# Output projection and second layer norm re-pipelined across the engines, with buffer moves and early staging of the first feed-forward weight slice

A Trainium2 kernel in raw Bass, reviewed for correctness before it was run.

## The reference

~~~python
import numpy as np
import jax
import jax.numpy as jnp
def _softmax(x, axis=-1):
    return jax.nn.softmax(x, axis=axis)
def _gelu(x):
    return jax.nn.gelu(x, approximate=True)
def _silu(x):
    return jax.nn.silu(x)
def _sigmoid(x):
    return jax.nn.sigmoid(x)
def _layernorm(x, axis=-1, eps=1e-05):
    m = jnp.mean(x, axis=axis, keepdims=True)
    v = jnp.var(x, axis=axis, keepdims=True)
    return (x - m) / jnp.sqrt(v + eps)
def _scatter_add(tgt, idx, src, axis=0):
    return tgt.at[idx].add(src)
def _segment_sum(src, seg, n):
    return jax.ops.segment_sum(src, seg, n)
kernel_name = 'mk_adaln_d1_jaxref_r4_6ecfae'
def setup_inputs(seed: int=0):
    np.random.seed(seed)
    _w = jnp.asarray
    def _L0_attn_setup():
        import jax, jax.numpy as jnp
        import numpy as np
        D_MODEL = 512
        NUM_HEADS = 16
        THETA = 10000.0
        def _rope(t, cos, sin):
            x_even = t[..., 0::2]
            x_odd = t[..., 1::2]
            rot = jnp.stack((-x_odd, x_even), axis=-1).reshape(t.shape)
            return t * cos + rot * sin
        key = jax.random.key(seed)
        ks = jax.random.split(key, 5)
        bs, S, d = (4, 512, D_MODEL)
        std = (2.0 / (d + d)) ** 0.5
        x = jax.random.normal(ks[0], (bs, S, d), dtype=jnp.float32)
        wq = jax.random.normal(ks[1], (d, d), dtype=jnp.float32) * std
        wk = jax.random.normal(ks[2], (d, d), dtype=jnp.float32) * std
        wv = jax.random.normal(ks[3], (d, d), dtype=jnp.float32) * std
        wo = jax.random.normal(ks[4], (d, d), dtype=jnp.float32) * std
        return {'x': x, 'wq': wq, 'wk': wk, 'wv': wv, 'wo': wo}
    _L0_attn_in = _L0_attn_setup()
    def _L0_ffn_setup():
        import jax, jax.numpy as jnp
        import numpy as np
        DIM_IN = 512
        DIM_HIDDEN = 2048
        key = jax.random.key(seed)
        k_x, k_g, k_u, k_d = jax.random.split(key, 4)
        s_in = 1.0 / np.sqrt(DIM_IN)
        s_hid = 1.0 / np.sqrt(DIM_HIDDEN)
        x = jax.random.normal(k_x, (4, 512, DIM_IN), dtype=jnp.float32)
        w_gate = jax.random.uniform(k_g, (DIM_HIDDEN, DIM_IN), jnp.float32, -s_in, s_in)
        w_up = jax.random.uniform(k_u, (DIM_HIDDEN, DIM_IN), jnp.float32, -s_in, s_in)
        w_down = jax.random.uniform(k_d, (DIM_IN, DIM_HIDDEN), jnp.float32, -s_hid, s_hid)
        return {'x': x, 'w_gate': w_gate, 'w_up': w_up, 'w_down': w_down}
    _L0_ffn_in = _L0_ffn_setup()
    _L0_c = _w((lambda *s: np.random.randn(*s).astype(np.float32) * 0.05)(2, 512))
    _L0_wmod = _w((lambda *s: np.random.randn(*s).astype(np.float32) * 0.05)(512, 6 * 512) * 512 ** (-0.5))
    _d = {'L0_attn_x': _L0_attn_in['x'], 'L0_attn_wq': _L0_attn_in['wq'], 'L0_attn_wk': _L0_attn_in['wk'], 'L0_attn_wv': _L0_attn_in['wv'], 'L0_attn_wo': _L0_attn_in['wo'], 'L0_ffn_w_gate': _L0_ffn_in['w_gate'], 'L0_ffn_w_up': _L0_ffn_in['w_up'], 'L0_ffn_w_down': _L0_ffn_in['w_down'], 'L0_c': _L0_c, 'L0_wmod': _L0_wmod}
    _x0 = _d['L0_attn_x']
    _d['L0_attn_x'] = jax.random.normal(jax.random.fold_in(jax.random.key(seed), 1), (2, 1024, 512), dtype=_x0.dtype)
    del _x0
    return _d
def reference(L0_attn_x, L0_attn_wq, L0_attn_wk, L0_attn_wv, L0_attn_wo, L0_ffn_w_gate, L0_ffn_w_up, L0_ffn_w_down, L0_c, L0_wmod):
    def _L0_attn_ref(x, wq, wk, wv, wo):
        import jax, jax.numpy as jnp
        import numpy as np
        D_MODEL = 512
        NUM_HEADS = 16
        THETA = 10000.0
        def _rope(t, cos, sin):
            x_even = t[..., 0::2]
            x_odd = t[..., 1::2]
            rot = jnp.stack((-x_odd, x_even), axis=-1).reshape(t.shape)
            return t * cos + rot * sin
        bs, S, d = x.shape
        H = NUM_HEADS
        dk = d // H
        q = (x @ wq.T).reshape(bs, S, H, dk).transpose(0, 2, 1, 3)
        k = (x @ wk.T).reshape(bs, S, H, dk).transpose(0, 2, 1, 3)
        v = (x @ wv.T).reshape(bs, S, H, dk).transpose(0, 2, 1, 3)
        half = dk // 2
        inv_freq = THETA ** (-2.0 * jnp.arange(half, dtype=jnp.float32) / dk)
        pos = jnp.arange(S, dtype=jnp.float32)
        ang = pos[:, None] * inv_freq[None, :]
        cos = jnp.repeat(jnp.cos(ang), 2, axis=-1)
        sin = jnp.repeat(jnp.sin(ang), 2, axis=-1)
        q = _rope(q, cos, sin)
        k = _rope(k, cos, sin)
        scale = 1.0 / jnp.sqrt(jnp.asarray(dk, dtype=x.dtype))
        attn = jnp.einsum('bhqd,bhkd->bhqk', q, k) * scale
        causal = jnp.tril(jnp.ones((S, S), dtype=bool))
        attn = jnp.where(causal, attn, -jnp.inf)
        probs = jax.nn.softmax(attn, axis=-1)
        out = jnp.einsum('bhqk,bhkd->bhqd', probs, v)
        out = out.transpose(0, 2, 1, 3).reshape(bs, S, d)
        return out @ wo.T
    def _L0_ffn_ref(x, w_gate, w_up, w_down):
        import jax, jax.numpy as jnp
        import numpy as np
        DIM_IN = 512
        DIM_HIDDEN = 2048
        gate = jnp.einsum('bsd,hd->bsh', x, w_gate)
        up = jnp.einsum('bsd,hd->bsh', x, w_up)
        gated = jax.nn.silu(gate) * up
        return jnp.einsum('bsh,dh->bsd', gated, w_down)
    x = L0_attn_x
    mod = (_silu(L0_c) @ L0_wmod).reshape(L0_c.shape[0], 6, 1, -1)
    sa, ca, ga, sb, cb, gb = (mod[:, 0], mod[:, 1], mod[:, 2], mod[:, 3], mod[:, 4], mod[:, 5])
    ga = (2 * (ga >= 0) - 1) * jnp.maximum(jnp.abs(ga), 0.25)
    gb = (2 * (gb >= 0) - 1) * jnp.maximum(jnp.abs(gb), 0.25)
    h = _layernorm(x, axis=-1) * (1 + ca) + sa
    x = x + ga * _L0_attn_ref(h, L0_attn_wq, L0_attn_wk, L0_attn_wv, L0_attn_wo)
    h = _layernorm(x, axis=-1) * (1 + cb) + sb
    x = x + gb * _L0_ffn_ref(h, L0_ffn_w_gate, L0_ffn_w_up, L0_ffn_w_down)
    return x
_drawn_inputs = setup_inputs
def setup_inputs(seed=0):
    import zlib
    import numpy as np
    out = dict(_drawn_inputs(seed))
    spreads = {}
    factors = {}
    for name, (base, spread) in spreads.items():
        noise = np.random.default_rng([zlib.crc32(name.encode()), seed]).standard_normal(out[name].shape)
        drawn = base * np.exp(spread * noise) if base else spread * noise
        out[name] = jnp.asarray(drawn.astype(out[name].dtype))
    for name, factor in factors.items():
        out[name] = (out[name] * factor).astype(out[name].dtype)
    return out
~~~

## The kernel before

This version passed the check below.

Parts that the change does not touch are left out, as marked.

~~~python
from contextlib import ExitStack
import numpy as np
import concourse.bass as bass
from concourse import mybir
B, S, D, H, HID = 2, 1024, 512, 16, 2048
DH = D // H
P = 128
NF = D // P
NI = S // P
NT = B * NI
HC = 256
NJ = HID // HC
NM = HC // P
TC = 512
NC = B * S // TC
TPC = TC // P
EPS = 1e-5
GATE_MIN = 0.25
MASKED = -3e38
F32, F32R, BF16 = mybir.dt.float32, mybir.dt.float32r, mybir.dt.bfloat16
ALU, ACT, AX = mybir.AluOpType, mybir.ActivationFunctionType, mybir.AxisListType
KB = 1024
R1, R2, R3, R4, R5 = 0, 64 * KB, 96 * KB, 128 * KB, 192 * KB + 128
UNITS = B * H
MAX_PIECES = [(i, k0, min(TC, (i + 1) * P - k0)) for i in range(NI) for k0 in range(0, (i + 1) * P, TC)]
NMP = len(MAX_PIECES)
SPLIT_TILES = TC // P
EXP_PIECES = [[(0, 0, 512)], [(1, 128, 384), (3, 384, 128)], [(0, 512, 512)], [(2, 256, 256), (6, 768, 256)],
# ... lines 29 to 32 left out
HALF_DONE = ((3, 2), (8, 7))
NEP = len(EXP_PIECES)
NTB = 3
assert NEP % NTB == 0 and NMP % 2 == 0
AHEAD = 3
LATE = 6
BEFORE = {6: [("m", 1)], 7: [("fill", 1)], 8: [("fill", 2)], 0: [("fill", 3)], 2: [("turn", 0)]}
AFTER = {5: [("m", 0)], 6: [("fill", 0)]}
MAX_AT = {7: (0, 1), 8: (2, 3), 0: (4, 5), 1: (6, 7), 2: (8, 9), 3: (10, 11)}
M_AT = (5, 6)
SPLIT_AT = 4
HIGH_AT = 1
OUT_AT = 3
EVAC_AT = (5, 1)
FILL_ORDER = (0, 2, 1, 3)
def adaln_block(nc, x, c_t, wmod_a, wmod_b, wqkv, wo, wffn, cos, sin, out):
    ctx = ExitStack()
    with ctx:
# ... lines 51 to 85 left out
        assert base + at <= nc.sbuf_usable_end
        qk_raw = sb("qk_raw", H * 2 * NT * DH, F32, R1)
        wmod_a_sb = sb("wmod_a_sb", 4 * NF * D, F32, R1)
        wqkv_st = sb("wqkv_st", 3 * NF * D, F32, R1 + 32 * KB)
        v_raw = sb("v_raw", H * NT * DH, F32, R2)
        wmod_b_sb = sb("wmod_b_sb", 2 * NF * D, F32, R3)
        x_t = [sb(f"x_t{u}", D, F32, R3 + (16 + 2 * u) * KB) for u in range(2)]
        gate_rep = sb("gate_rep", 2 * NF * B * P, F32, R3 + 20 * KB)
        h1 = [sb(f"h1_{u}", D, F32, R3 + (28 + 2 * u) * KB) for u in range(2)]
# ... lines 95 to 104 left out
        VH = 2 * DH + 1
        VB = (NI * VH * 4 + 31) // 32 * 32
        v_head = [sb(f"v_head{u}", NI * VH, F32R, R4 + 60 * KB + u * VB) for u in range(2)]
        assert R4 + 60 * KB + 2 * VB <= R5
        o_cols = sb("o_cols", S, F32, R4 + 56 * KB)
        rope_a = sb("rope_a", 2 * NI * DH, F32, R4 + 50 * KB)
        rope_b = sb("rope_b", 2 * NI * DH, F32, R4 + 52 * KB)
        roped = sb("roped", 2 * NI * DH, F32, R4 + 54 * KB)
        wo_st = sb("wo_st", NF * D, F32, R4)
        o_all = sb("o_all", NT * D, F32, R3)
        wo_gated = sb("wo_gated", NF * D, F32, R1)
        o_tile = [sb(f"o_tile{u}", D, F32, R1 + (16 + 2 * u) * KB) for u in range(2)]
        o_hi = [sb(f"o_hi{u}", D, F32R, R1 + (20 + 2 * u) * KB) for u in range(2)]
        o_lo = [sb(f"o_lo{u}", D, F32R, R1 + (24 + 2 * u) * KB) for u in range(2)]
        xn2 = [sb(f"xn2_{u}", D, F32, R1 + (28 + 2 * u) * KB) for u in range(2)]
        h2 = [sb(f"h2_{u}", D, F32, R1 + (8 + 2 * u) * KB) for u in range(2)]
        wo_hi = [sb(f"wo_hi{b}", NF * D, F32R, R1 + (32 + 16 * b) * KB) for b in range(B)]
        wo_lo = [sb(f"wo_lo{b}", NF * D, F32R, R1 + (40 + 16 * b) * KB) for b in range(B)]
        x_res = sb("x_res", NT * D, F32, R2)
        h2_hi = sb("h2_hi", NF * B * S, F32R, R4)
        h2_lo = sb("h2_lo", NF * B * S, F32R, R4 + 32 * KB)
        GU, DN = 2 * NF * HC, NM * D
        w_gu_hi = [sb(f"w_gu_hi{v}", GU, F32R, R1 + 32 * v * KB) for v in range(2)]
        w_gu_lo = [sb(f"w_gu_lo{v}", GU, F32R, R1 + (32 * v + 8) * KB) for v in range(2)]
        w_dn_hi = [sb(f"w_dn_hi{v}", B * DN, F32R, R1 + (32 * v + 16) * KB) for v in range(2)]
        w_dn_lo = [sb(f"w_dn_lo{v}", B * DN, F32R, R1 + (32 * v + 24) * KB) for v in range(2)]
        wffn_st = sb("wffn_st", GU + DN, F32, R3)
        hidden = sb("hidden", NM * TC, F32, R3 + 12 * KB)
        hid_hi = [sb(f"hid_hi{v}", NM * TC, F32R, R3 + (16 + 8 * v) * KB) for v in range(2)]
        hid_lo = [sb(f"hid_lo{v}", NM * TC, F32R, R3 + (20 + 8 * v) * KB) for v in range(2)]
        dn_gated = sb("dn_gated", DN, F32, R5 + 1 * KB + 512)
        assert dn_gated.shape[1] * 4 <= 4 * KB
        wide = [ctx.enter_context(nc.psum_tensor(f"wide{k}", [P, 1024], F32)) for k in range(2)]
        bank = [ctx.enter_context(nc.psum_tensor(f"bank{k}", [P, 512], F32)) for k in range(4)]
        st_bank = [wide[0][:, 0:TC], wide[0][:, TC:2 * TC], wide[1][:, 0:TC]]
        turned = wide[1][:, TC:2 * TC]
        def sem(name):
            return ctx.enter_context(nc.semaphore(name))
# ... lines 143 to 175 left out
        block = ctx.enter_context(nc.Block())
        def after(eng, semaphore, count):
            if isinstance(count, int) and count <= 0:
                return
            eng.wait_ge(semaphore, count)
        def apart(eng):
            eng.sem_inc(apart_marks, 1)
        x_rows = x.rearrange("(t p) d -> t p d", p=P)
# ... lines 184 to 187 left out
        SA, CA, SB, CB = range(4)
        @block.sync
        def _(sp):
            for u in range(B):
                sp.dma_start(x_t[u][:, :], x_rows[u * NI]).then_inc(x_in[u], 16)
            sp.dma_start(c_sb[:, :], c_t[:, :]).then_inc(c_in, 16)
            sp.dma_start(wmod_a_sb[:, :], wmod_a[:, :]).then_inc(wmod_a_in, 16)
            sp.dma_start(cos_sb[:, :], cos[:, :]).then_inc(rope_in, 16)
            sp.dma_start(sin_sb[:, :], sin[:, :]).then_inc(rope_in, 16)
            sp.dma_start(wmod_b_sb[:, :], wmod_b[:, :]).then_inc(wmod_b_in, 16)
            with sp.Fori(1, NI) as i:
                for u in range(B):
                    sp.wait_ge(xn_done, 2 * i + u - 1)
                    sp.dma_start(x_t[u][:, :], x[bass.ds((i + u * NI) * P, P), :]).then_inc(x_in[u], 16)
            sp.wait_ge(qk_filled, 4 * (UNITS - 1))
            sp.dma_start(wo_st[:, :], wo[:, :]).then_inc(wo_in, 16)
            sp.wait_ge(v_staged, UNITS)
            for b in range(B):
                sp.dma_start(x_res[:, b * NI * D:(b + 1) * NI * D].rearrange("p (t d) -> p t d", d=D),
                             x[b * S:(b + 1) * S, :].rearrange("(t p) d -> p t d", p=P)).then_inc(xr_in, 16)
            sp.wait_ge(o_staged, NT)
            sp.dma_start(wffn_st[:, :], wffn[0:P, :]).then_inc(wffn_in, 16)
            with sp.Fori(1, NJ) as j:
                sp.wait_ge(wffn_read, j)
                sp.dma_start(wffn_st[:, :], wffn[bass.ds(j * P, P), :]).then_inc(wffn_in, 16)
            for c in range(NC):
                sp.wait_ge(res_done, NT + ((NJ - 1) * NC + c + 1) * TPC)
                sp.dma_start(out_rows[c],
                             x_res[:, c * TPC * D:(c + 1) * TPC * D].rearrange("p (t d) -> p t d", d=D)
                             ).then_inc(stored, 16)
            sp.wait_ge(stored, 16 * NC)
        @block.tensor
        def _(pe):
            def mod_columns(ps, w, kinds, done):
                for kk in range(kinds):
                    for ch in range(NF):
                        for f in range(NF):
                            o = (kk * NF + ch) * B
                            w0 = (kk * NF + f) * D + ch * P
                            last = nc.tensor.matmul(ps[:, o:o + B], w[:, w0:w0 + P], silu_c[:, f * B:(f + 1) * B],
                                                    start=(f == 0), stop=(f == NF - 1))
                last.then_inc(done, 1)
            pe.wait_ge(silu_done, 1)
            pe.wait_ge(wmod_a_in, 16)
            mod_columns(bank[3], wmod_a_sb, 4, mod_mm)
            def transpose_xn(i, u):
                pe.wait_ge(xn_done, 2 * i + u + 1)
                after(pe, h_done, 2 * i + u - 1)
                for f in range(NF):
                    last = nc.tensor.transpose(bank[u][:, f * P:(f + 1) * P], xn1[u][:, f * P:(f + 1) * P], ident[:, :])
                last.then_inc(xn_t, 1)
            def project(i, u):
                pe.wait_ge(hi_done, 2 * i + u + 1)
                pe.wait_ge(lo_done, 2 * i + u + 1)
                for w, (ps, done, read) in enumerate((
# ... lines 243 to 247 left out
                    for a, ww in ((h1_hi, wqkv_hi), (h1_hi, wqkv_lo), (h1_lo, wqkv_hi)):
                        for f in range(NF):
# ... lines 250 to 252 left out
                            n += 1
                    last.then_inc(done, 1)
            pe.wait_ge(consts, 5)
            transpose_xn(0, 0)
# ... lines 257 to 270 left out
            pe.wait_ge(wmod_b_in, 16)
            pe.wait_ge(v_out, NT)
            mod_columns(bank[2], wmod_b_sb, 2, gate_mm)
            pe.wait_ge(q_out, NT)
            pe.wait_ge(k_out, NT)
            pe.wait_ge(gate_rep_done, 1)
            for g in range(2 * B):
                kind, b = divmod(g, B)
                for f in range(NF):
                    r = ((kind * NF + f) * B + b) * P
                    last = nc.tensor.transpose(wide[g // 2][:, (g % 2) * 512 + f * P:(g % 2) * 512 + (f + 1) * P],
                                               gate_rep[:, r:r + P], ident[:, :])
            last.then_inc(gate_bc, 1)
            def fill_stack(n, u, q):
                after(pe, stack_done, n + 1)
# ... lines 286 to 357 left out
            def turn_output(n, ahead):
# ... lines 359 to 365 left out
                inst.then_inc(o_turned, 1)
            def unit(n, u, first, ahead):
                for s in range(NEP):
                    late = s >= LATE
# ... lines 370 to 409 left out
            for u in range(B):
                unit(2 * (H - 1) + u, u, False, 1 - u)
            weigh_low(UNITS - 1, 1, NEP - 1)
            turn_output(UNITS - 1, 0)
            def transpose_o(i, u):
                pe.wait_ge(o_staged, 2 * i + u + 1)
                after(pe, o_lo_done, 2 * i + u - 1)
                for f in range(NF):
                    inst = nc.tensor.transpose(bank[u][:, f * P:(f + 1) * P], o_tile[u][:, f * P:(f + 1) * P], ident[:, :])
                inst.then_inc(o_t, 1)
            def project_out(i, u):
                pe.wait_ge(o_hi_done, 2 * i + u + 1)
                pe.wait_ge(o_lo_done, 2 * i + u + 1)
                after(pe, res_done, 2 * i + u - 1)
                n = 0
                for a, w in ((o_hi, wo_hi), (o_hi, wo_lo), (o_lo, wo_hi)):
                    for f in range(NF):
                        inst = nc.tensor.matmul(bank[2 + u][:, :], a[u][:, f * P:(f + 1) * P], w[u][:, f * D:(f + 1) * D],
                                                start=(n == 0), stop=(n == 3 * NF - 1))
                        n += 1
                inst.then_inc(attn_mm, 1)
            def transpose_xn2(i, u):
                pe.wait_ge(xn_done, NT + 2 * i + u + 1)
                after(pe, h2_done, 2 * i + u - 1)
                for f in range(NF):
                    inst = nc.tensor.transpose(wide[u][:, f * P:(f + 1) * P], xn2[u][:, f * P:(f + 1) * P], ident[:, :])
                inst.then_inc(xn2_t, 1)
            pe.wait_ge(head_out, UNITS)
            transpose_o(0, 0)
            pe.wait_ge(wo_ready, 2)
            transpose_o(0, 1)
            project_out(0, 0)
            def project_out_pair(i):
                transpose_o(i + 1, 0)
                project_out(i, 1)
                transpose_xn2(i, 0)
                transpose_o(i + 1, 1)
                project_out(i + 1, 0)
                transpose_xn2(i, 1)
            project_out_pair(0)
            with pe.Fori(1, NI - 1) as i:
                project_out_pair(i)
            project_out(NI - 1, 1)
            transpose_xn2(NI - 1, 0)
            transpose_xn2(NI - 1, 1)
            def gate_up(w, v, c):
                for m in range(NM):
                    for side, (ps, done, read) in enumerate(((wide[0], gate_ps, silu_ps), (wide[1], up_ps, gated))):
                        after(pe, read, NM * (w - 1) + m + 1)
                        n = 0
                        for ww, a in ((w_gu_hi, h2_hi), (w_gu_lo, h2_hi), (w_gu_hi, h2_lo)):
                            for f in range(NF):
                                w0 = (side * NF + f) * HC + m * P
                                a0 = f * B * S + c * TC
# ... lines 464 to 467 left out
            def down(w, v, c):
# ... lines 469 to 471 left out
                for t in range(TPC):
                    pe.wait_ge(res_done, NT + TPC * (w - 1) + t + 1)
                    n = 0
                    for a, ww in ((hid_hi, w_dn_hi), (hid_hi, w_dn_lo), (hid_lo, w_dn_hi)):
                        for m in range(NM):
                            inst = nc.tensor.matmul(bank[t][:, :], a[p][:, m * TC + t * P:m * TC + (t + 1) * P],
                                                    ww[v][:, (b * NM + m) * D:(b * NM + m + 1) * D],
                                                    start=(n == 0), stop=(n == 3 * NM - 1))
                            n += 1
                    inst.then_inc(down_ps, 1)
            pe.wait_ge(h2_hi_done, NT)
            pe.wait_ge(h2_lo_done, NT)
            pe.wait_ge(res_done, NT)
            def slice_pair(jj, last):
                for n in range(2 * NC):
                    w, v, c = jj * 2 * NC + n, n // NC, n % NC
                    if not (last and n == 2 * NC - 1):
                        v1, c1 = (n + 1) // NC % 2, (n + 1) % NC
                        if c1 == 0:
                            pe.wait_ge(w_gu_ready, jj * 2 + v + 2)
                        gate_up(w + 1, v1, c1)
                    if c == 0:
                        pe.wait_ge(w_dn_ready, jj * 2 + v + 1)
                    down(w, v, c)
            pe.wait_ge(w_gu_ready, 1)
            gate_up(0, 0, 0)
            with pe.Fori(0, NJ // 2 - 1) as jj:
                slice_pair(jj, False)
            slice_pair(NJ // 2 - 1, True)
        @block.scalar
        def _(act):
            act.dma_start(wqkv_st[:, :], wqkv[:, :]).then_inc(wqkv_in, 16)
            act.wait_ge(c_in, 16)
            nc.scalar.activation(silu_c[:, :], c_sb[:, :], ACT.Silu).then_inc(silu_done, 1)
            def std_of(u, count):
                act.wait_ge(aggr, count)
                nc.scalar.activation(std[:, u:u + 1], mv[:, 2 * u + 1:2 * u + 2], ACT.Sqrt,
                                     bias=eps_sb[:, 0:1]).then_inc(std_done, 1)
# ... lines 510 to 519 left out
            def store_qk(i, u):
                o = (i + u * NI) * DH
                view = qk_raw[:, :].rearrange("p (h w n) -> p h w n", h=H, w=2)
                for which, (mm, done) in enumerate(((q_mm, q_out), (k_mm, k_out))):
                    act.wait_ge(mm, 2 * i + u + 1)
                    nc.scalar.activation(view[:, :, which, bass.ds(o, DH)],
                                         wide[u][:, which * 512:(which + 1) * 512].rearrange("p (h d) -> p h d", d=DH),
                                         ACT.Copy).then_inc(done, 1)
# ... lines 528 to 559 left out
            def empty_output(n, half):
                act.wait_ge(pv_done, NEP * n + HALF_DONE[half][0] + 1)
                after(act, o_turned, n)
                nc.scalar.activation(o_cols[0:VH, half * TC:(half + 1) * TC], bank[2 + half][0:VH, :], ACT.Copy
                                     ).then_inc(o_cols_out, 1)
            def unit(n, u, first, ahead):
                for s in range(NEP):
                    late = s >= LATE
# ... lines 568 to 576 left out
                    elif ahead >= 1:
                        exponentials(n + 1, s + AHEAD - NEP)
            act.wait_ge(v_out, NT)
            for q in range(4):
                empty_stack(0, 0, q)
# ... lines 582 to 585 left out
            for u in range(B):
                unit(u, u, u == 0, 2)
            with act.Fori(1, H - 1) as h:
                for u in range(B):
                    unit(2 * h + u, u, False, 2)
            for u in range(B):
                unit(2 * (H - 1) + u, u, False, 1 - u)
            empty_output(UNITS - 1, 1)
            def high_o(i, u):
                act.wait_ge(o_t, 2 * i + u + 1)
                after(act, attn_mm, 2 * i + u - 1)
                nc.scalar.activation(o_hi[u][:, :], bank[u][:, :], ACT.Copy).then_inc(o_hi_done, 1)
            def modulate2(i, u):
                act.wait_ge(xn2_t, 2 * i + u + 1)
                after(act, h2_lo_done, 2 * i + u - 1)
                for f in range(NF):
                    inst = nc.scalar.activation(h2[u][:, f * P:(f + 1) * P], wide[u][:, f * P:(f + 1) * P], ACT.Identity,
                                                bias=mod(SB, f, u), scale=mod(CB, f, u))
                inst.then_inc(h2_done, 1)
                act.wait_ge(h2_done, 2 * i + u + 1)
                nc.scalar.activation(h2_hi[:, :].rearrange("p (f n) -> p f n", f=NF)[:, :, bass.ds((i + u * NI) * P, P)],
                                     h2[u][:, :].rearrange("p (f n) -> p f n", f=NF), ACT.Copy).then_inc(h2_hi_done, 1)
            act.wait_ge(head_out, UNITS)
            act.wait_ge(wo_ready, 2)
            high_o(0, 0)
            high_o(0, 1)
            def pair3(i):
                std_of(0, NT + 2 * i + 1)
                high_o(i + 1, 0)
                modulate2(i, 0)
                std_of(1, NT + 2 * i + 2)
                high_o(i + 1, 1)
                modulate2(i, 1)
            pair3(0)
            with act.Fori(1, NI - 1) as i:
                pair3(i)
            for u in range(2):
                std_of(u, NT + 2 * (NI - 1) + u + 1)
            for u in range(2):
                modulate2(NI - 1, u)
            def unit(w, p):
                for m in range(NM):
                    act.wait_ge(gate_ps, NM * w + m + 1)
                    after(act, hid_lo_done, w)
                    nc.scalar.activation(hidden[:, m * TC:(m + 1) * TC], wide[0][:, m * TC:(m + 1) * TC],
                                         ACT.Silu).then_inc(silu_ps, 1)
                act.wait_ge(gated, NM * (w + 1))
                after(act, down_ps, TPC * (w - 1))
                nc.scalar.activation(hid_hi[p][:, :], hidden[:, :], ACT.Copy).then_inc(hid_hi_done, 1)
            act.wait_ge(o_staged, NT)
            unit(0, 0)
            unit(1, 1)
            with act.Fori(1, NJ * NC // 2) as ww:
                unit(2 * ww, 0)
                unit(2 * ww + 1, 1)
        @block.vector
        def _(dve):
            def normalise(src, dst, u, count):
                apart(dve)
                nc.vector.bn_stats(stat6[:, 6 * u:6 * u + 6], src).then_inc(stats, 1)
                dve.wait_ge(stats, count)
                apart(dve)
                nc.vector.bn_aggr(mv[:, 2 * u:2 * u + 2], stat6[:, 6 * u:6 * u + 6]).then_inc(aggr, 1)
                dve.wait_ge(std_done, count)
                nc.vector.reciprocal(rstd[:, u:u + 1], std[:, u:u + 1]).then_inc(rstd_done, 1)
                dve.wait_ge(rstd_done, count)
                nc.vector.tensor_scalar(dst, src, mv[:, 2 * u:2 * u + 1], rstd[:, u:u + 1], ALU.subtract, ALU.mult
                                        ).then_inc(xn_done, 1)
            def norm1(i, u):
                dve.wait_ge(x_in[u], 16 * (i + 1))
                after(dve, xn_t, 2 * i + u - 1)
                normalise(x_t[u][:, :], xn1[u][:, :], u, 2 * i + u + 1)
            def store_v(i, u):
                dve.wait_ge(v_mm, 2 * i + u + 1)
                nc.vector.tensor_copy(v_raw[:, :].rearrange("p (h n) -> p h n", h=H)[:, :, bass.ds((i + u * NI) * DH, DH)],
                                      bank[2 + u][:, :].rearrange("p (h d) -> p h d", d=DH)).then_inc(v_out, 1)
            dve.wait_ge(consts, 5)
            norm1(0, 0)
            norm1(0, 1)
            dve.wait_ge(mod_mm, 1)
            one_plus = modcol[:, :].rearrange("p (k n) -> p k n", k=4)
            ps_kinds = bank[3][:, 0:4 * NF * B].rearrange("p (k n) -> p k n", k=4)
            for kind in range(4):
                inst = nc.vector.tensor_scalar(one_plus[:, kind], ps_kinds[:, kind], float(kind in (CA, CB)), None, ALU.add)
            inst.then_inc(mod_done, 1)
            for w in range(3):
                dve.wait_ge(wqkv_hi_done, w + 1)
                seg = slice(w * NF * D, (w + 1) * NF * D)
                nc.vector.tensor_tensor(wqkv_lo[:, seg], wqkv_st[:, seg], wqkv_hi[:, seg].bitcast(F32), ALU.subtract
                                        ).then_inc(wqkv_lo_done, 1)
            with dve.Fori(0, NI - 1) as i:
                norm1(i + 1, 0)
                store_v(i, 0)
# ... lines 679 to 683 left out
            gps = bank[2][:, 0:2 * NF * B]
            nc.vector.tensor_scalar(gatesgn[:, :], gps, 0.0, 2.0, ALU.is_ge, ALU.mult).then_inc(gate_col, 1)
            dve.wait_ge(gate_col, 1)
            nc.vector.tensor_scalar(gatesgn[:, :], gatesgn[:, :], -1.0, None, ALU.add).then_inc(gate_col, 1)
            dve.wait_ge(gate_col, 2)
            nc.vector.tensor_tensor(gatecol[:, :], gps, gatesgn[:, :], ALU.mult).then_inc(gate_col, 1)
            dve.wait_ge(gate_col, 3)
            nc.vector.tensor_scalar(gatecol[:, :], gatecol[:, :], GATE_MIN, None, ALU.max).then_inc(gate_col, 1)
            dve.wait_ge(gate_col, 4)
            nc.vector.tensor_tensor(gatecol[:, :], gatecol[:, :], gatesgn[:, :], ALU.mult).then_inc(gate_col, 1)
            dve.wait_ge(gate_col, 5)
            nc.vector.tensor_copy(gate_rep[:, :].rearrange("p (g r) -> p g r", r=P),
# ... lines 696 to 700 left out
            def maxima(n, u, j):
# ... lines 702 to 706 left out
                dve.wait_ge(scores, NMP * n + j + 1)
                nc.vector.tensor_reduce(dst, bank[j % 2][:, 0:width], AX.X, ALU.max, negate=True).then_inc(row_max, 1)
            def split_probs(n, j):
                dve.wait_ge(exp_done, NEP * n + j + 1)
# ... lines 711 to 713 left out
            def split_maxima(n, u):
# ... lines 715 to 721 left out
                after(dve, m_filled, 2 * (n - 1))
                nc.vector.tensor_copy(parts[:, :, 0], m).then_inc(m_step, 1)
                dve.wait_ge(m_step, 2 * n + 2)
                nc.vector.tensor_tensor(parts[:, :, 1], m, parts[:, :, 0].bitcast(F32), ALU.subtract).then_inc(m_ready, 1)
            def empty_maxima(n, u, half):
                dve.wait_ge(m_filled, 2 * n + half + 1)
                nc.vector.tensor_copy(qk_t[u][0:2, half * 512:(half + 1) * 512], turned[0:2, :]).then_inc(m_emptied, 1)
            def head_output(n, u, h):
                dve.wait_ge(o_turned, n + 1)
                ps = turned[:, 0:NI * (DH + 1)].rearrange("p (i e) -> p i e", e=DH + 1)
                after(dve, head_out, n)
                nc.vector.reciprocal(rinv[:, u * NI:(u + 1) * NI], ps[:, :, DH]).then_inc(rinv_done, 1)
                dve.wait_ge(rinv_done, n + 1)
                dst = o_all[:, u * NI * D:(u + 1) * NI * D].rearrange("p (i n) -> p i n", i=NI)[:, :, bass.ds(h * DH, DH)]
                nc.vector.tensor_tensor(dst, ps[:, :, 0:DH],
                                        rinv[:, u * NI:(u + 1) * NI].unsqueeze(2).broadcast_to([P, NI, DH]), ALU.mult
                                        ).then_inc(head_out, 1)
            def stack_high(n, u):
                dve.wait_ge(roped_done, n + 1)
# ... lines 741 to 745 left out
                inst.then_inc(stack_hi, 1)
            def unit(n, u, h, first, ahead):
                for s in range(NEP):
                    for step, half in ((M_AT[0] + 1, 0), (M_AT[1], 1)):
# ... lines 750 to 761 left out
                    if s == HIGH_AT and ahead >= 2:
                        stack_high(n + 2, u)
            dve.wait_ge(v_mm, NT)
            for u in range(B):
                st = stack[u][:, :].rearrange("p (w t s d) -> p w t s d", w=2, s=4, d=DH)
                for w in range(2):
                    inst = nc.vector.tensor_copy(st[:, w, :, 0],
                                                 part0[:, w * DH:(w + 1) * DH].unsqueeze(1).broadcast_to([P, NI, DH]))
            inst.then_inc(stack_const, 1)
# ... lines 771 to 779 left out
            for u in range(B):
                unit(u, u, 0, u == 0, 2)
            with dve.Fori(1, H - 1) as h:
                for u in range(B):
                    unit(2 * h + u, u, h, False, 2)
            for u in range(B):
                unit(2 * (H - 1) + u, u, H - 1, False, 1 - u)
            head_output(UNITS - 1, 1, H - 1)
            def low_o(i, u):
                dve.wait_ge(o_hi_done, 2 * i + u + 1)
                after(dve, attn_mm, 2 * i + u - 1)
                nc.vector.tensor_tensor(o_lo[u][:, :], bank[u][:, :], o_hi[u][:, :].bitcast(F32), ALU.subtract
                                        ).then_inc(o_lo_done, 1)
            def residual(i, u):
                tile = x_res[:, bass.ds((i + u * NI) * D, D)]
                dve.wait_ge(attn_mm, 2 * i + u + 1)
                nc.vector.tensor_tensor(tile, bank[2 + u][:, :], tile, ALU.add).then_inc(res_done, 1)
                dve.wait_ge(res_done, 2 * i + u + 1)
                after(dve, xn2_t, 2 * i + u - 1)
                normalise(tile, xn2[u][:, :], u, NT + 2 * i + u + 1)
            dve.wait_ge(xr_in, 16 * B)
            low_o(0, 0)
            low_o(0, 1)
            def pair3(i):
                residual(i, 0)
                low_o(i + 1, 0)
                residual(i, 1)
                low_o(i + 1, 1)
            pair3(0)
            with dve.Fori(1, NI - 1) as i:
                pair3(i)
            for u in range(2):
                residual(NI - 1, u)
            def gate_hidden(w):
                for m in range(NM):
                    seg = slice(m * TC, (m + 1) * TC)
                    dve.wait_ge(up_ps, NM * w + m + 1)
                    dve.wait_ge(silu_ps, NM * w + m + 1)
                    nc.vector.tensor_tensor(hidden[:, seg], wide[1][:, seg], hidden[:, seg], ALU.mult).then_inc(gated, 1)
            def accumulate(w, c):
                for t in range(TPC):
                    tile = x_res[:, (c * TPC + t) * D:(c * TPC + t + 1) * D]
                    dve.wait_ge(down_ps, TPC * w + t + 1)
                    nc.vector.tensor_tensor(tile, bank[t][:, :], tile, ALU.add).then_inc(res_done, 1)
            def slice_pair(jj, last):
                for n in range(2 * NC):
                    w = jj * 2 * NC + n
                    if not (last and n == 2 * NC - 1):
                        gate_hidden(w + 1)
                    accumulate(w, n % NC)
            gate_hidden(0)
            with dve.Fori(0, NJ // 2 - 1) as jj:
                slice_pair(jj, False)
            slice_pair(NJ // 2 - 1, True)
        @block.gpsimd
        def _(pool):
# ... lines 836 to 883 left out
            def stage_v(n, u, h):
# ... lines 885 to 887 left out
                dst = v_head[u][:, :].rearrange("p (t e) -> p t e", e=VH)
                pool.tensor_copy(dst[:, :, 0:DH], src).then_inc(v_hi_done, 1)
                pool.wait_ge(v_hi_done, n + 1)
                apart(pool)
                pool.tensor_tensor(dst[:, :, DH:2 * DH], src, dst[:, :, 0:DH].bitcast(F32), ALU.subtract
                                   ).then_inc(v_staged, 1)
            def stack_low(n, u):
# ... lines 895 to 899 left out
                inst.then_inc(stack_done, 1)
            def stage_unit(n, u, h, first):
                rotate(n, u, h)
                if not first:
                    stage_v(n - 1, 1 - u, h - (1 - u))
                stack_low(n, u)
            pool.wait_ge(rope_in, 32)
            pool.wait_ge(q_out, NT)
            pool.wait_ge(k_out, NT)
            pool.wait_ge(v_out, NT)
            for u in range(B):
                pool.tensor_copy(v_head[u][:, :].rearrange("p (t e) -> p t e", e=VH)[:, :, 2 * DH], ones[:, :])
            for u in range(B):
                stage_unit(u, u, 0, u == 0)
            with pool.Fori(1, H) as h:
                for u in range(B):
                    stage_unit(2 * h + u, u, h, False)
            stage_v(UNITS - 1, 1, H - 1)
            pool.wait_ge(wo_in, 16)
            pool.wait_ge(gate_done, 1)
            for b in range(B):
                g = gates[:, b * D:(b + 1) * D]
                after(pool, wo_ready, b)
                for f in range(NF):
                    seg = slice(f * D, (f + 1) * D)
                    inst = pool.tensor_tensor(wo_gated[:, seg], wo_st[:, seg], g, ALU.mult)
                inst.then_inc(wo_step, 1)
                pool.wait_ge(wo_step, 2 * b + 1)
                pool.tensor_copy(wo_hi[b][:, :], wo_gated[:, :]).then_inc(wo_step, 1)
                pool.wait_ge(wo_step, 2 * b + 2)
                pool.tensor_tensor(wo_lo[b][:, :], wo_gated[:, :], wo_hi[b][:, :].bitcast(F32), ALU.subtract
                                   ).then_inc(wo_ready, 1)
            def stage_o(i, u):
                after(pool, o_t, 2 * i + u - 1)
                apart(pool)
                pool.tensor_copy(o_tile[u][:, :], o_all[:, bass.ds((i + u * NI) * D, D)]).then_inc(o_staged, 1)
            def low_h2(i, u):
                pool.wait_ge(h2_hi_done, 2 * i + u + 1)
                seg = bass.ds((i + u * NI) * P, P)
                hi = h2_hi[:, :].rearrange("p (f n) -> p f n", f=NF)[:, :, seg]
                lo = h2_lo[:, :].rearrange("p (f n) -> p f n", f=NF)[:, :, seg]
                pool.tensor_tensor(lo, h2[u][:, :].rearrange("p (f n) -> p f n", f=NF), hi.bitcast(F32), ALU.subtract
                                   ).then_inc(h2_lo_done, 1)
            pool.wait_ge(head_out, UNITS)
            stage_o(0, 0)
            stage_o(0, 1)
            with pool.Fori(0, NI - 1) as i:
                for u in range(2):
                    stage_o(i + 1, u)
                for u in range(2):
                    low_h2(i, u)
            for u in range(2):
                low_h2(NI - 1, u)
            def stage_slice(j, v, part):
                gu = wffn_st[:, 0:GU]
                if part == 0:
                    pool.wait_ge(wffn_in, 16 * (j + 1))
                    after(pool, down_ps, (j - 1) * NC * TPC)
                    apart(pool)
                    pool.tensor_copy(w_gu_hi[v][:, :], gu).then_inc(gu_split, 1)
                elif part == 1:
                    pool.wait_ge(gu_split, j + 1)
                    pool.tensor_tensor(w_gu_lo[v][:, :], gu, w_gu_hi[v][:, :].bitcast(F32), ALU.subtract
                                       ).then_inc(w_gu_ready, 1)
                else:
                    b = part - 2
                    g = gates[:, (B + b) * D:(B + b + 1) * D]
                    seg = slice(b * DN, (b + 1) * DN)
                    if b == 1:
                        pool.wait_ge(dn_ready_0, j + 1)
                    multiplied, split = ((dn_mul, dn_ready_0), (wffn_read, w_dn_ready))[b]
                    for m in range(NM):
                        inst = pool.tensor_tensor(dn_gated[:, m * D:(m + 1) * D],
                                                  wffn_st[:, GU + m * D:GU + (m + 1) * D], g, ALU.mult)
                    inst.then_inc(multiplied, 1)
                    pool.wait_ge(multiplied, j + 1)
                    apart(pool)
                    pool.tensor_copy(w_dn_hi[v][:, seg], dn_gated[:, :]).then_inc(dn_split, 1)
                    pool.wait_ge(dn_split, 2 * j + b + 1)
# ... lines 979 to 981 left out
                pool.wait_ge(hid_hi_done, w + 1)
                after(pool, down_ps, TPC * (w - 1))
                pool.tensor_tensor(hid_lo[p][:, :], hidden[:, :], hid_hi[p][:, :].bitcast(F32), ALU.subtract
                                   ).then_inc(hid_lo_done, 1)
            def slice_units(j, stage_v):
                for c in range(NC):
                    low_hidden(j * NC + c, c % 2)
                    if stage_v is not None:
                        stage_slice(j + 1, stage_v, c)
            pool.wait_ge(h2_hi_done, NT)
            for part in range(4):
                stage_slice(0, 0, part)
            slice_units(0, 1)
            with pool.Fori(0, NJ // 2 - 1) as jj:
                slice_units(2 * jj + 1, 0)
                slice_units(2 * jj + 2, 1)
            slice_units(NJ - 1, None)
def kernel(L0_attn_x, L0_attn_wq, L0_attn_wk, L0_attn_wv, L0_attn_wo, L0_ffn_w_gate, L0_ffn_w_up, L0_ffn_w_down,
           L0_c, L0_wmod):
    import concourse.bacc as _bacc
    from concourse.bass_utils import run_bass_kernel_spmd as _run
    def rows(w):
        w = np.asarray(w)
# ... lines 1005 to 1013 left out
    sign = np.tile(np.array([-1.0, 1.0], np.float32), DH // 2)
# ... lines 1015 to 1031 left out
    args = [nc.dram_tensor(k, v.shape, F32, kind="ExternalInput").ap() for k, v in arrays.items()]
    out = nc.dram_tensor("out_dram", (B * S, D), F32, kind="ExternalOutput").ap()
# ... lines 1034 to 1037 left out
~~~

## The change

The stretch between attention and the feed-forward block is reordered so that each engine works a full tile pair ahead. TensorE transposes pair i+1 before projecting pair i, and transposes the normalised tiles one pair later. VectorE takes over staging of the attention output and splits the norm into moments and normalise, so that ScalarE's square root is hidden behind other work. `h2` and `wo_gated` move so that GpSimd can split the first gate/up weights while the last tiles are still in flight, and the first `wffn` load starts once the six `o_all` tiles under it have been staged.

~~~diff
--- before.py
+++ after.py
@@ -111,14 +111,14 @@
         rope_b = sb("rope_b", 2 * NI * DH, F32, R4 + 52 * KB)
         roped = sb("roped", 2 * NI * DH, F32, R4 + 54 * KB)
         wo_st = sb("wo_st", NF * D, F32, R4)
         o_all = sb("o_all", NT * D, F32, R3)
-        wo_gated = sb("wo_gated", NF * D, F32, R1)
+        wo_gated = sb("wo_gated", NF * D, F32, R1 + 8 * KB)
         o_tile = [sb(f"o_tile{u}", D, F32, R1 + (16 + 2 * u) * KB) for u in range(2)]
         o_hi = [sb(f"o_hi{u}", D, F32R, R1 + (20 + 2 * u) * KB) for u in range(2)]
         o_lo = [sb(f"o_lo{u}", D, F32R, R1 + (24 + 2 * u) * KB) for u in range(2)]
         xn2 = [sb(f"xn2_{u}", D, F32, R1 + (28 + 2 * u) * KB) for u in range(2)]
-        h2 = [sb(f"h2_{u}", D, F32, R1 + (8 + 2 * u) * KB) for u in range(2)]
+        h2 = [sb(f"h2_{u}", D, F32, R5 + (1 + 2 * u) * KB + 512) for u in range(2)]
         wo_hi = [sb(f"wo_hi{b}", NF * D, F32R, R1 + (32 + 16 * b) * KB) for b in range(B)]
         wo_lo = [sb(f"wo_lo{b}", NF * D, F32R, R1 + (40 + 16 * b) * KB) for b in range(B)]
         x_res = sb("x_res", NT * D, F32, R2)
         h2_hi = sb("h2_hi", NF * B * S, F32R, R4)
@@ -204,9 +204,9 @@
             sp.wait_ge(v_staged, UNITS)
             for b in range(B):
                 sp.dma_start(x_res[:, b * NI * D:(b + 1) * NI * D].rearrange("p (t d) -> p t d", d=D),
                              x[b * S:(b + 1) * S, :].rearrange("(t p) d -> p t d", p=P)).then_inc(xr_in, 16)
-            sp.wait_ge(o_staged, NT)
+            sp.wait_ge(o_staged, 2 * -(-(GU + DN) // D))
             sp.dma_start(wffn_st[:, :], wffn[0:P, :]).then_inc(wffn_in, 16)
             with sp.Fori(1, NJ) as j:
                 sp.wait_ge(wffn_read, j)
                 sp.dma_start(wffn_st[:, :], wffn[bass.ds(j * P, P), :]).then_inc(wffn_in, 16)
@@ -434,25 +434,28 @@
                 for f in range(NF):
                     inst = nc.tensor.transpose(wide[u][:, f * P:(f + 1) * P], xn2[u][:, f * P:(f + 1) * P], ident[:, :])
                 inst.then_inc(xn2_t, 1)
             pe.wait_ge(head_out, UNITS)
-            transpose_o(0, 0)
+            for u in range(2):
+                transpose_o(0, u)
             pe.wait_ge(wo_ready, 2)
-            transpose_o(0, 1)
-            project_out(0, 0)
-            def project_out_pair(i):
-                transpose_o(i + 1, 0)
-                project_out(i, 1)
-                transpose_xn2(i, 0)
-                transpose_o(i + 1, 1)
-                project_out(i + 1, 0)
-                transpose_xn2(i, 1)
-            project_out_pair(0)
-            with pe.Fori(1, NI - 1) as i:
+            def project_out_pair(i, first=False, last=False):
+                if not last:
+                    for u in range(2):
+                        transpose_o(i + 1, u)
+                for u in range(2):
+                    project_out(i, u)
+                if not first:
+                    for u in range(2):
+                        transpose_xn2(i - 1, u)
+            project_out_pair(0, first=True)
+            project_out_pair(1)
+            with pe.Fori(2, NI - 2) as i:
                 project_out_pair(i)
-            project_out(NI - 1, 1)
-            transpose_xn2(NI - 1, 0)
-            transpose_xn2(NI - 1, 1)
+            project_out_pair(NI - 2)
+            project_out_pair(NI - 1, last=True)
+            for u in range(2):
+                transpose_xn2(NI - 1, u)
             def gate_up(w, v, c):
                 for m in range(NM):
                     for side, (ps, done, read) in enumerate(((wide[0], gate_ps, silu_ps), (wide[1], up_ps, gated))):
                         after(pe, read, NM * (w - 1) + m + 1)
@@ -478,10 +481,8 @@
                                                     ww[v][:, (b * NM + m) * D:(b * NM + m + 1) * D],
                                                     start=(n == 0), stop=(n == 3 * NM - 1))
                             n += 1
                     inst.then_inc(down_ps, 1)
-            pe.wait_ge(h2_hi_done, NT)
-            pe.wait_ge(h2_lo_done, NT)
             pe.wait_ge(res_done, NT)
             def slice_pair(jj, last):
                 for n in range(2 * NC):
                     w, v, c = jj * 2 * NC + n, n // NC, n % NC
@@ -493,8 +494,10 @@
                     if c == 0:
                         pe.wait_ge(w_dn_ready, jj * 2 + v + 1)
                     down(w, v, c)
             pe.wait_ge(w_gu_ready, 1)
+            pe.wait_ge(h2_hi_done, NT)
+            pe.wait_ge(h2_lo_done, NT)
             gate_up(0, 0, 0)
             with pe.Fori(0, NJ // 2 - 1) as jj:
                 slice_pair(jj, False)
             slice_pair(NJ // 2 - 1, True)
@@ -606,22 +609,24 @@
                 nc.scalar.activation(h2_hi[:, :].rearrange("p (f n) -> p f n", f=NF)[:, :, bass.ds((i + u * NI) * P, P)],
                                      h2[u][:, :].rearrange("p (f n) -> p f n", f=NF), ACT.Copy).then_inc(h2_hi_done, 1)
             act.wait_ge(head_out, UNITS)
             act.wait_ge(wo_ready, 2)
-            high_o(0, 0)
-            high_o(0, 1)
-            def pair3(i):
-                std_of(0, NT + 2 * i + 1)
-                high_o(i + 1, 0)
-                modulate2(i, 0)
-                std_of(1, NT + 2 * i + 2)
-                high_o(i + 1, 1)
-                modulate2(i, 1)
-            pair3(0)
-            with act.Fori(1, NI - 1) as i:
+            for u in range(2):
+                high_o(0, u)
+            def pair3(i, first=False, last=False):
+                for u in range(2):
+                    if not last:
+                        high_o(i + 1, u)
+                    std_of(u, NT + 2 * i + u + 1)
+                if not first:
+                    for u in range(2):
+                        modulate2(i - 1, u)
+            pair3(0, first=True)
+            pair3(1)
+            with act.Fori(2, NI - 2) as i:
                 pair3(i)
-            for u in range(2):
-                std_of(u, NT + 2 * (NI - 1) + u + 1)
+            pair3(NI - 2)
+            pair3(NI - 1, last=True)
             for u in range(2):
                 modulate2(NI - 1, u)
             def unit(w, p):
                 for m in range(NM):
@@ -639,21 +644,23 @@
                 unit(2 * ww, 0)
                 unit(2 * ww + 1, 1)
         @block.vector
         def _(dve):
-            def normalise(src, dst, u, count):
+            def moments(src, u, count):
                 apart(dve)
                 nc.vector.bn_stats(stat6[:, 6 * u:6 * u + 6], src).then_inc(stats, 1)
                 dve.wait_ge(stats, count)
                 apart(dve)
                 nc.vector.bn_aggr(mv[:, 2 * u:2 * u + 2], stat6[:, 6 * u:6 * u + 6]).then_inc(aggr, 1)
+            def normalise(src, dst, u, count):
                 dve.wait_ge(std_done, count)
                 nc.vector.reciprocal(rstd[:, u:u + 1], std[:, u:u + 1]).then_inc(rstd_done, 1)
                 dve.wait_ge(rstd_done, count)
                 nc.vector.tensor_scalar(dst, src, mv[:, 2 * u:2 * u + 1], rstd[:, u:u + 1], ALU.subtract, ALU.mult
                                         ).then_inc(xn_done, 1)
             def norm1(i, u):
                 dve.wait_ge(x_in[u], 16 * (i + 1))
+                moments(x_t[u][:, :], u, 2 * i + u + 1)
                 after(dve, xn_t, 2 * i + u - 1)
                 normalise(x_t[u][:, :], xn1[u][:, :], u, 2 * i + u + 1)
             def store_v(i, u):
                 dve.wait_ge(v_mm, 2 * i + u + 1)
@@ -789,28 +796,43 @@
                 dve.wait_ge(o_hi_done, 2 * i + u + 1)
                 after(dve, attn_mm, 2 * i + u - 1)
                 nc.vector.tensor_tensor(o_lo[u][:, :], bank[u][:, :], o_hi[u][:, :].bitcast(F32), ALU.subtract
                                         ).then_inc(o_lo_done, 1)
+            def stage_o(i, u):
+                after(dve, o_t, 2 * i + u - 1)
+                apart(dve)
+                nc.vector.tensor_copy(o_tile[u][:, :], o_all[:, bass.ds((i + u * NI) * D, D)]).then_inc(o_staged, 1)
             def residual(i, u):
                 tile = x_res[:, bass.ds((i + u * NI) * D, D)]
                 dve.wait_ge(attn_mm, 2 * i + u + 1)
                 nc.vector.tensor_tensor(tile, bank[2 + u][:, :], tile, ALU.add).then_inc(res_done, 1)
-                dve.wait_ge(res_done, 2 * i + u + 1)
+            def norm2(i, u):
                 after(dve, xn2_t, 2 * i + u - 1)
-                normalise(tile, xn2[u][:, :], u, NT + 2 * i + u + 1)
+                normalise(x_res[:, bass.ds((i + u * NI) * D, D)], xn2[u][:, :], u, NT + 2 * i + u + 1)
+            def pair3(i, low=True, stage=True):
+                for u in range(2):
+                    residual(i, u)
+                    if low:
+                        low_o(i + 1, u)
+                    dve.wait_ge(res_done, 2 * i + u + 1)
+                    moments(x_res[:, bass.ds((i + u * NI) * D, D)], u, NT + 2 * i + u + 1)
+                    if stage:
+                        stage_o(i + 2, u)
+                for u in range(2):
+                    norm2(i, u)
+            dve.wait_ge(head_out, UNITS)
+            for u in range(2):
+                stage_o(0, u)
+            for u in range(2):
+                low_o(0, u)
+            for u in range(2):
+                stage_o(1, u)
             dve.wait_ge(xr_in, 16 * B)
-            low_o(0, 0)
-            low_o(0, 1)
-            def pair3(i):
-                residual(i, 0)
-                low_o(i + 1, 0)
-                residual(i, 1)
-                low_o(i + 1, 1)
             pair3(0)
-            with dve.Fori(1, NI - 1) as i:
+            with dve.Fori(1, NI - 2) as i:
                 pair3(i)
-            for u in range(2):
-                residual(NI - 1, u)
+            pair3(NI - 2, stage=False)
+            pair3(NI - 1, low=False, stage=False)
             def gate_hidden(w):
                 for m in range(NM):
                     seg = slice(m * TC, (m + 1) * TC)
                     dve.wait_ge(up_ps, NM * w + m + 1)
@@ -928,29 +950,15 @@
                 pool.tensor_copy(wo_hi[b][:, :], wo_gated[:, :]).then_inc(wo_step, 1)
                 pool.wait_ge(wo_step, 2 * b + 2)
                 pool.tensor_tensor(wo_lo[b][:, :], wo_gated[:, :], wo_hi[b][:, :].bitcast(F32), ALU.subtract
                                    ).then_inc(wo_ready, 1)
-            def stage_o(i, u):
-                after(pool, o_t, 2 * i + u - 1)
-                apart(pool)
-                pool.tensor_copy(o_tile[u][:, :], o_all[:, bass.ds((i + u * NI) * D, D)]).then_inc(o_staged, 1)
             def low_h2(i, u):
                 pool.wait_ge(h2_hi_done, 2 * i + u + 1)
                 seg = bass.ds((i + u * NI) * P, P)
                 hi = h2_hi[:, :].rearrange("p (f n) -> p f n", f=NF)[:, :, seg]
                 lo = h2_lo[:, :].rearrange("p (f n) -> p f n", f=NF)[:, :, seg]
                 pool.tensor_tensor(lo, h2[u][:, :].rearrange("p (f n) -> p f n", f=NF), hi.bitcast(F32), ALU.subtract
                                    ).then_inc(h2_lo_done, 1)
-            pool.wait_ge(head_out, UNITS)
-            stage_o(0, 0)
-            stage_o(0, 1)
-            with pool.Fori(0, NI - 1) as i:
-                for u in range(2):
-                    stage_o(i + 1, u)
-                for u in range(2):
-                    low_h2(i, u)
-            for u in range(2):
-                low_h2(NI - 1, u)
             def stage_slice(j, v, part):
                 gu = wffn_st[:, 0:GU]
                 if part == 0:
                     pool.wait_ge(wffn_in, 16 * (j + 1))
@@ -987,10 +995,18 @@
                 for c in range(NC):
                     low_hidden(j * NC + c, c % 2)
                     if stage_v is not None:
                         stage_slice(j + 1, stage_v, c)
-            pool.wait_ge(h2_hi_done, NT)
-            for part in range(4):
+            with pool.Fori(0, NI - 2) as i:
+                for u in range(2):
+                    low_h2(i, u)
+            for i in range(NI - 2, NI):
+                stage_slice(0, 0, i - (NI - 2))
+                for u in range(2):
+                    low_h2(i, u)
+            pool.wait_ge(xn2_t, NT)
+            pool.wait_ge(attn_mm, NT)
+            for part in range(2, 4):
                 stage_slice(0, 0, part)
             slice_units(0, 1)
             with pool.Fori(0, NJ // 2 - 1) as jj:
                 slice_units(2 * jj + 1, 0)
~~~

## The check

The check is the build for the chip, then a run in the instruction-level simulator with its race detector on. The run must end, and the outputs must be finite and agree with the reference within bounds. The ways it can end:

A. it passes
B. a data race: two accesses to the same memory (SBUF, PSUM or DRAM) that nothing orders, a PSUM bank conflict among them
C. a semaphore race: a wait that different increments can meet, or an increment or clear that is not ordered with a wait and can change what the wait sees
D. deadlock or hang: instructions wait on each other for ever, whether the build finds the cycle, the simulator stops, or the run times out
E. NaN or inf turns up in an output or on the way
F. wrong values: finite, but they differ from the reference by more than the check allows
G. a read of memory that was never written or still holds another tile's data, or an access out of bounds
H. the build refuses the kernel: no space, an operand or instruction that the hardware rules do not allow, or a check of the builder such as low-precision accumulation
I. the chip stops the program with an error

## The review, before the run

Write k = 2i+u for a tile. A wait written as `2 * i + u - 1` means that tile k-2 is done.

**Deadlock.** Over round i:
- PE runs T(i+1), P(i), X(i-1).
- ACT runs H(i+1) interleaved with std(i), then modulate(i-1).
- DVE runs residual(i), low_o(i+1), moments(i), stage_o(i+2), then norm2(i).

T(i+1) needs stage_o(i+1) and low_o(i), both from DVE round i-1. P(i) needs high_o(i) and low_o(i) from round i-1. norm2(i) needs X(i-1), which needs norm2(i-1) and modulate(i-2). No cycle appears, and the prologue and tail also close. The loops cover i = 2..5 on PE and ACT and 1..5 on DVE. stage_o runs 4 + 12 = 16 times and low_o 16 times.

**Early wffn load.** `2 * -(-(GU + DN) // D)` is 12. `wffn_st` covers 12 KB of `o_all`, which is tiles 0..5 of u=0; stage_o(5,0) is count 11. Safe. `hidden` and `hid_*` still follow ACT's `act.wait_ge(o_staged, NT)`.

**Norm split.** bn_aggr rewrites `mv` after waiting on `stats`, which a later DVE instruction raises than the old reader. `std` and `rstd` are covered through `aggr` and `std_done`. The counts stay NT+k+1 in order. Moving `xn_t` after the moments in norm1 is harmless, because only `xn1` needs it.

**PSUM.** T(k) waits for low_o(k-2), P(k) for residual(k-2), and X(k) for `h2_done` of k-2. `gate_up` waits for `h2_hi_done` NT before reusing `wide`. Safe.

**SBUF moves.**
- `w_gu_hi[0]` at R1..8K no longer covers `wo_gated`.
- `w_gu_lo[0]` covers `wo_gated`, but follows the `gu_split` wait.
- `w_dn_*[0]` covers `o_tile`, `o_hi`, `o_lo` and `xn2`; the `xn2_t` and `attn_mm` waits cover those.
- `o_tile` is now written by DVE over old `qk_raw`; Pool's reads there are ordered through `roped_done`.
- `h2_lo` follows attention through `h2_hi_done`, since ACT waited for `head_out`.

**Least trusted: `h2` over `dn_gated`.** Both now start at R5+1.5K. `h2[0]` is the first 2 KB of `dn_gated` and `h2[1]` the second. ACT's accesses are closed by low_h2's `h2_hi_done` wait. Pool's own reads are not.

low_h2(7,0) and low_h2(7,1) read `h2` and raise `h2_lo_done` to 15 and 16. Pool then waits only on `xn2_t` and `attn_mm`, which PE raises before those reads. `stage_slice(0, 0, 2)` has no wait for b = 0, so its first `pool.tensor_tensor(dn_gated[...]` writes both halves straight away. Pool never waits for `h2_lo_done`. ACT's last wait on it is 14, so no indirect chain exists either. Only Pool program order separates the reads from the writes.

The kernel elsewhere does not treat program order as enough. `if b == 1: pool.wait_ge(dn_ready_0, j + 1)` guards exactly this write-after-read on `dn_gated`, and `after(pool, wo_ready, b)` guards it on `wo_gated`. Before the change, the write over `h2` was `w_gu_lo`, behind the `gu_split` wait on a later Pool instruction. The Trainium skill's GPSIMD Engine Reference says that consecutive Pool instructions are not a barrier between cores. Each core keeps to its own partitions here, so silicon is probably safe. A detector that wants completion observed would still report the pair. `pool.wait_ge(h2_lo_done, NT)` would close it.

A smaller doubt is what else lives at R5+1.5K. That allocation is not shown, and `h2` now occupies it earlier than `dn_gated` did.

**Numerics and build.** The arithmetic is unchanged, the alignment is fine, and the index expressions match forms already used.

A 0.43, B 0.48, C 0.01, D 0.02, E 0.01, F 0.02, G 0.01, H 0.02, I 0.00

Forecast: B

## The result

The version failed with a data race.

~~~text
RaceCondition: Single-core race (core 0)
WRITE(dn_gated_145) without proper synchronization with prior op READ(h2_0_122) which is Pool instruction #323, but this WRITE is only synchronized with Pool instructions through #321.
Prior Instruction I-5892 :  PL TensorTensor wait:S[h2_hi_done]>=15 out=[dt.float32r@h2_lo_130_set+896:[[8192, 128], [2048, 4], [1, 128]]] in=[dt.float32@h2_0_122_set:[[512, 128], [1, 512]], dt.float32@h2_hi_129_set+896:[[8192, 128], [2048, 4], [1, 128]]] op=AluOpType.subtract  update:S[h2_lo_done]++1
Current Instruction I-5897 :  PL TensorTensor wait:S[attn_mm]>=16 out=[dt.float32@dn_gated_145_set:[[1024, 128], [1, 512]]] in=[dt.float32@wffn_st_139_set+2048:[[3072, 128], [1, 512]], dt.float32@gates_56_set+1024:[[2048, 128], [1, 512]]] op=AluOpType.mult 
~~~

## The repair

A later version passed the same check. Against the failing version:

~~~diff
--- before.py
+++ after.py
@@ -930,33 +930,34 @@
             pool.wait_ge(k_out, NT)
             pool.wait_ge(v_out, NT)
             for u in range(B):
                 pool.tensor_copy(v_head[u][:, :].rearrange("p (t e) -> p t e", e=VH)[:, :, 2 * DH], ones[:, :])
             for u in range(B):
                 stage_unit(u, u, 0, u == 0)
             with pool.Fori(1, H) as h:
                 for u in range(B):
                     stage_unit(2 * h + u, u, h, False)
-            stage_v(UNITS - 1, 1, H - 1)
             pool.wait_ge(wo_in, 16)
             pool.wait_ge(gate_done, 1)
             for b in range(B):
                 g = gates[:, b * D:(b + 1) * D]
                 after(pool, wo_ready, b)
                 for f in range(NF):
                     seg = slice(f * D, (f + 1) * D)
                     inst = pool.tensor_tensor(wo_gated[:, seg], wo_st[:, seg], g, ALU.mult)
                 inst.then_inc(wo_step, 1)
                 pool.wait_ge(wo_step, 2 * b + 1)
                 pool.tensor_copy(wo_hi[b][:, :], wo_gated[:, :]).then_inc(wo_step, 1)
                 pool.wait_ge(wo_step, 2 * b + 2)
                 pool.tensor_tensor(wo_lo[b][:, :], wo_gated[:, :], wo_hi[b][:, :].bitcast(F32), ALU.subtract
                                    ).then_inc(wo_ready, 1)
+                if b == 0:
+                    stage_v(UNITS - 1, 1, H - 1)
             def low_h2(i, u):
                 pool.wait_ge(h2_hi_done, 2 * i + u + 1)
                 seg = bass.ds((i + u * NI) * P, P)
                 hi = h2_hi[:, :].rearrange("p (f n) -> p f n", f=NF)[:, :, seg]
                 lo = h2_lo[:, :].rearrange("p (f n) -> p f n", f=NF)[:, :, seg]
                 pool.tensor_tensor(lo, h2[u][:, :].rearrange("p (f n) -> p f n", f=NF), hi.bitcast(F32), ALU.subtract
                                    ).then_inc(h2_lo_done, 1)
             def stage_slice(j, v, part):
                 gu = wffn_st[:, 0:GU]
@@ -999,18 +1000,19 @@
             with pool.Fori(0, NI - 2) as i:
                 for u in range(2):
                     low_h2(i, u)
             for i in range(NI - 2, NI):
                 stage_slice(0, 0, i - (NI - 2))
                 for u in range(2):
                     low_h2(i, u)
             pool.wait_ge(xn2_t, NT)
             pool.wait_ge(attn_mm, NT)
+            pool.wait_ge(h2_lo_done, NT)
             for part in range(2, 4):
                 stage_slice(0, 0, part)
             slice_units(0, 1)
             with pool.Fori(0, NJ // 2 - 1) as jj:
                 slice_units(2 * jj + 1, 0)
                 slice_units(2 * jj + 2, 1)
             slice_units(NJ - 1, None)
 def kernel(L0_attn_x, L0_attn_wq, L0_attn_wk, L0_attn_wv, L0_attn_wo, L0_ffn_w_gate, L0_ffn_w_up, L0_ffn_w_down,
            L0_c, L0_wmod):
~~~

## Which parts matter

Each of these was run through the same check:

- only the part of the repair at lines 939 to 939 (from `stage_v(UNITS - 1, 1, H - 1)`) of the failing version: deadlocked ("DeadlockException: Deadlock detected! / simulate(): machine quiescent with 6 timeline(s) still parked — deadlock: /   core 0 I-1648: parked on SemWait { wait: SyncWait { sync_type: semaphore, id: 140, ant_name: Some("v_staged"), wait_mode: sem_ge_imm, wait_value: Some(32), wait_reg: None }, receive_overhead_ns: 12 }")
- only the part of the repair at lines 954 to 954 (from `def low_h2(i, u):`) of the failing version: failed with a data race ("RaceCondition: Single-core race (core 0) / READ(v_raw_77) without proper synchronization with prior op WRITE(x_res_128) that updates xr_in to 32, but this READ only waited on xr_in >= 0. The prior op is SDMA packets on HWDGE queue of SP (qSPDynamicHW) engines 0,1,2,3,4,5,6,7,8,9,10,11,12,13,14,15 (#23 on engine 0). / Prior Instruction I-189 :  SP DMACopy out=[dt.float32@x_res_128_set+4096:[[8192, 128], [512, 8], [1, 512]]] in=[dt.float32@x_dram_set+524288:[[512, 128], [65536, 8], [1, 512]]] queue=qSPDynamicHW mode=Copy oob_is_err=True cce_op=AluOpType.by")
- only the part of the repair at lines 1008 to 1008 (from `for part in range(2, 4):`) of the failing version: passed the check

## Why

**The overlap.** The change moves `h2` to `R5 + (1 + 2 * u) * KB + 512`. `dn_gated` already starts at `R5 + 1 * KB + 512` and holds `DN` = 1024 floats, which is 4 KB. So `h2[0]` is its first 2 KB and `h2[1]` its second. The two names share bytes, so their accesses have to be ordered.

**The two instructions.** The prior one waits for `h2_hi_done` >= 15 and writes `h2_lo` at +896. A wait of `2 * i + u + 1` = 15 gives i = 7, u = 0, and 7 * 128 = 896, so it is `low_h2(7, 0)`, reading `h2[0]`. The current one reads `wffn_st` at +2048, which is `GU`, and `gates` at +1024, which is `B * D`. It is therefore the m = 0, b = 0 multiply of `stage_slice(0, 0, 2)`, writing the first 512 floats of `dn_gated`.

**What Pool has observed.** Its last instructions run in this order:
1. `low_h2(6, 0)`
2. `low_h2(6, 1)`
3. `stage_slice(0, 0, 1)`, one subtract into `w_gu_lo`
4. `low_h2(7, 0)`
5. `low_h2(7, 1)`
6. the waits on `xn2_t` and `attn_mm`
7. the write to `dn_gated`

PE can raise `xn2_t` and `attn_mm` to 16 before either of the last two reads, so those waits say nothing about them. The latest news of Pool's own progress comes through ACT. `modulate2(7, 1)` waits `after(act, h2_lo_done, 2 * i + u - 1)` = 14, and 14 is the increment of `low_h2(6, 1)`. ACT then raises `h2_hi_done` to 16, which `low_h2(7, 1)` waits for.

If `low_h2(7, 0)` is #323, counting back makes the subtract #322 and `low_h2(6, 1)` #321. That fits "through #321" exactly. The numbering is counted from the code; the tool does not name #321.

The m = 1 multiply has the same gap against `low_h2(7, 1)` and `h2[1]`. The output printed holds one report, so that pair is not shown.

**Why it was ordered before.** `h2` then lay under `w_gu_lo[0]`. That was written in part 1, behind `pool.wait_ge(gu_split, j + 1)`, and the copy raising `gu_split` came after every `low_h2`. The move replaced this with an overlap whose first writer, part 2 with b = 0, has no wait on Pool's own work.

**The repair.** `pool.wait_ge(h2_lo_done, NT)` before `for part in range(2, 4):` is the whole cure. Run alone, it passed. `h2_lo_done` rises by one as each `low_h2` completes, so 16 means both last reads of `h2` are done before either half of `dn_gated` is written. It adds a real ordering on the reading instructions, and does not merely silence the check.

**The rest has nothing to do with this race.** The other two edits move `stage_v(UNITS - 1, 1, H - 1)` to after the b = 0 share of `wo`. They only work together.
- With the removal alone, `stage_v` runs 1 + 2 * 15 = 31 times. SP's `sp.wait_ge(v_staged, UNITS)`, after its `wo_st` load, needs 32. No Pool line can supply the last increment, which is the deadlock shown.
- With the insertion alone, the call runs twice. The first run brings `v_staged` to 32 and lets SP load `x_res` over `v_raw`, both at R2. The second reads `v_raw` without waiting on that load.

Why the later version moves the call is not settled by these runs.

## On a chip

Probably only the checker objects, though nothing here was run on a chip. The Trainium skill's GPSIMD Engine Reference says a core starts its share of the next Pool instruction once it has finished its share of the previous one, and that the danger lies in partitions served by a different core; here the reads and the overwriting multiplies cover the same 128 partitions, so each core meets only its own 16. That page's measurement is of stale reads after a write, not of this write after a read.

## The review in hindsight

The forecast was right, and so was the cause. The deciding step was to set the new address of `h2` beside that of `dn_gated` and then ask which wait tells Pool that its own reads are done. The answer, "ACT's last wait on it is 14", matches the tool's "through #321". The line proposed, `pool.wait_ge(h2_lo_done, NT)`, is the one that passed when applied alone.

One detail is loose. The review says the first multiply "writes both halves straight away". The loop `for m in range(NM):` issues two instructions, and the first covers only `h2[0]`, which is why the report names `h2_0` and `low_h2(7, 0)`.

The argument that "silicon is probably safe" held A at 0.43. The guard `if b == 1: pool.wait_ge(dn_ready_0, j + 1)` on this very buffer already showed that the kernel does not leave reuse of that buffer to Pool program order there.

The doubt over what else lies at R5+1.5K did not show up in the check: the one-line repair passes with the same address.

## What to carry to other kernels

When a buffer moves to a new address, list the buffers that share its new bytes, and for each overwriting instruction find a wait that proves the last reads and writes of the old contents complete. The ordering that protected the old address does not travel with it.
Do this for reader and writer on the same engine too: this race detector does not accept Pool program order as ordering.
Work out the highest count that other engines' waits pass back. Here a chain two tiles behind covered tile 13 and left the last two open, and a wait for the final count on the reader's own semaphore closed them.
